# A change to a kernel

A Trainium2 kernel in raw Bass. Each change is traced through the code before it is run; then its result is given, and at the end why.

## The inputs

From the reference program:

~~~python
kernel_name = 'mk_seq_preln_d1_jaxref_r8_e99c20'
~~~

The reference program's inputs, by name, type and shape:

~~~text
L0_attn_hidden_size: float32 [2, 1024, 512]
L0_attn_Wq_c: float32 [192, 512]
L0_attn_bq_c: float32 [192]
L0_attn_Wq_up: float32 [6144, 192]
L0_attn_bq_up: float32 [6144]
L0_attn_Wkv_c: float32 [128, 512]
L0_attn_bkv_c: float32 [128]
L0_attn_Wkv_up: float32 [8192, 64]
L0_attn_bkv_up: float32 [8192]
L0_attn_Wo: float32 [512, 128]
L0_attn_bo: float32 [512]
L0_ffn_k0: bool [512, 512]
L0_ffn_s0: float32 []
L0_ffn_k1: bool [512, 512]
L0_ffn_s1: float32 []
L0_ffn_k2: bool [512, 512]
L0_ffn_s2: float32 []
~~~

## The kernel

This version passes the check below. Parts that the changes do not touch are left out, as marked.

~~~python
from contextlib import ExitStack
from functools import partial
import numpy as np
import concourse.bass as bass
from concourse import mybir
F32 = mybir.dt.float32
F32R = mybir.dt.float32r
F16 = mybir.dt.float16
U8 = mybir.dt.uint8
I32 = mybir.dt.int32
ACT = mybir.ActivationFunctionType
ALU = mybir.AluOpType
AX = mybir.AxisListType
ds = bass.ds
P = 128
NH = 32
NOPE, ROPE, VH = 128, 64, 128
QHEAD = NOPE + ROPE
QL, KVL = 192, 64
QB = QL - P
HID = 512
KT = HID // P
BATCH, SEQ = 2, 1024
TOK = BATCH * SEQ
TT = TOK // P
BLK = 512
NB = TOK // BLK
UN = BLK // P
KEYT = SEQ // P
NG = NB * NH
EPS = 1e-5
SCALE = float(1.0 / np.sqrt(QHEAD))
EXC = round(HID * 0.8)
INH = float(np.float32(-0.8 / (1.0 - 0.8)))
R_WK = QL
R_BK = R_WK + KVL
R_BQ = R_BK + 1
R_QR = R_BQ + 1
R_N = R_QR + 2 * ROPE
HG = 4
LIFT = float(12 * np.log(2.0))
NORM_MAX = 23.0
TINY = 1e-30
def f32(ap):
    return ap.bitcast(F32)
def prepare(nc, dram, keep):
    with ExitStack() as ctx:
        sb = lambda n, s, d=F32: ctx.enter_context(nc.sbuf_tensor(n, s, d))
        ps = lambda n: ctx.enter_context(nc.psum_tensor(n, [P, 512], F32))
        sem = lambda n: ctx.enter_context(nc.semaphore(n))
# ... lines 51 to 94 left out
        W = 66
        B0 = UN * KVL
        REACH, TERM, TOP = 3, 6, 7
# ... lines 98 to 100 left out
        block = ctx.enter_context(nc.Block())
        def turns(eng, head, turn):
            head(0)
            with eng.Fori(0, NB - 1) as n:
                turn(n, n + 1)
            turn(NB - 1, None)
        @block.gpsimd
        def _(pool):
            for free in (emptied, proj_out, latent_low, n_out, split_done, xn_used, xnL_ready, xnL_ready, *split_out):
                pool.sem_inc(free, 1)
            nc.gpsimd.memset(ident[:], 0.0).then_inc(const, 1)
            nc.gpsimd.memset(ones[:], 1.0).then_inc(const, 1)
            nc.gpsimd.memset(eps[:], EPS).then_inc(const, 1)
            nc.gpsimd.memset(scales[:], SCALE).then_inc(const, 1)
            nc.gpsimd.memset(ones_all[:], 1.0).then_inc(const, 1)
            pool.sem_inc(squared, 1)
            pool.wait_ge(const, 5)
            nc.gpsimd.affine_select(out=ident[:], in_=ident[:], compare_op=ALU.not_equal, fill=1.0, base=0,
                                    pattern=[[-1, P]], channel_multiplier=1).then_inc(const, 1)
            pool.wait_ge(wlH_ready, 1)
            pool.wait_ge(xn_ready, UN)
            for j in range(3):
                c = slice(j * P, (j + 1) * P)
                nc.gpsimd.tensor_tensor(wlL[:, :, c], wl[:, :, c], f32(wlH[:, :, c]), ALU.subtract).then_inc(wlL_ready, 1)
            def scale_rope(n, i):
                pool.wait_ge(raw_in[i], 16 * n + 16)
                pool.wait_ge(split_done, 2 * n + i + 1)
                nc.gpsimd.tensor_tensor(full[:, :, :, KVL:P], raw[i][:, :, R_QR:R_N].rearrange("p h (s c) -> p h s c", s=2),
                                        scales[:], ALU.mult).then_inc(rope_done, 1)
            def low_latents(n, which):
                tok = ds(n * BLK, BLK)
                for j in which:
                    src, rows, part = ((kvf, P, "kvT"), (qaf, P, "qa"), (qbf, P, "qb"))[j]
                    pool.wait_ge(proj_out, 3 * n + j + 2)
                    high = keep[part + "H"][0:rows, tok]
                    nc.gpsimd.tensor_tensor(keep[part + "L"][0:rows, tok], src[0:rows, :], high if j == 0 else f32(high),
                                            ALU.subtract).then_inc(latent_low, 1)
            nc.gpsimd.memset(wsum[:], 0.0).then_inc(wsum_clear, 1)
            nc.gpsimd.memset(f32(split[1][:, :, 0, :]), 0.0).then_inc(wsum_clear, 1)
            nc.gpsimd.memset(f32(split[1][0:QB, :, 2, :]), 0.0).then_inc(wsum_clear, 1)
            with pool.Fori(0, NB - 1) as n:
                scale_rope(n, 0)
                low_latents(n, range(3))
                scale_rope(n, 1)
            scale_rope(NB - 1, 0)
            low_latents(NB - 1, (0,))
            scale_rope(NB - 1, 1)
            low_latents(NB - 1, (1, 2))
        @block.sync
        def _(sp):
            def load(g, i):
                sp.dma_start(raw[i][:], dram["raw"][g].rearrange("p (h c) -> p h c", h=HG)).then_inc(raw_in[i], 16)
            def load_x(n):
                sp.wait_ge(x_in, 16 * n)
                sp.dma_start(x_all[:, UN * n:UN * (n + 1), :],
                             dram["x"][n * BLK:(n + 1) * BLK, :].rearrange("(t p) d -> p t d", p=P)).then_inc(x_in, 16)
            def store(g, i):
                sp.dma_start(dram["weff"][g].rearrange("h p c -> p h c"),
                             f32(split[i][:].rearrange("p h t c -> p h (t c)"))).then_inc(split_out[i], 16)
            for half, loaded in enumerate((x_half, x_in)):
                sp.dma_start(x_all[:, 2 * half:2 * half + 2, :],
                             dram["x"][2 * half * P:2 * (half + 1) * P, :].rearrange("(t p) d -> p t d", p=P)).then_inc(loaded, 16)
            sp.dma_start(wl[:], dram["wlT"].rearrange("(k p) c -> p k c", p=P)).then_inc(w_in, 16)
            sp.dma_start(pb[:], dram["pb"]).then_inc(w_in, 16)
            load_x(1)
            load(0, 0)
            load(1, 1)
            sp.dma_start(bqr[P - ROPE:P, :], dram["bqrT"]).then_inc(bias_in, 16)
            load_x(2)
            load_x(3)
            with sp.Fori(0, groups // 2 - 1) as g2:
                for i in range(2):
                    sp.wait_ge(half_done, 4 * g2 + 2 * i + 1)
                    load(2 * g2 + i + 2, i)
                    sp.wait_ge(split_done, 2 * g2 + i + 2)
                    store(2 * g2 + i, i)
            for i in range(2):
                sp.wait_ge(split_done, groups + i)
                store(groups - 2 + i, i)
            for i in range(2):
                sp.wait_ge(split_out[i], 16 * (groups // 2) + 1)
            for i in range(2):
                sp.dma_start(f32(keep["weff"][i][:].rearrange("p t c -> p (t c)")),
                             dram["weff_h"][i]).then_inc(keep["weff_in"][i], 16)
        @block.tensor
        def _(pe):
            mm = nc.tensor.matmul
            def turned(n, tiles):
                for t in tiles:
                    pe.wait_ge(xnL_ready, UN * n + t + 1)
                    pe.wait_ge(xn_ready, UN * n + t + 1)
                    for k in range(KT):
                        last = nc.tensor.transpose(psT[t % 2][:, k * P:(k + 1) * P], xn[:, t, k * P:(k + 1) * P], ident[:])
                    last.then_inc(xn_used, 1)
            def project(n, which):
                if 0 in which:
                    pe.wait_ge(xnL_ready, UN * n + UN + 2)
                    pe.wait_ge(proj_out, 3 * n + 1)
                for j in which:
                    out, c = (psA, psB, psC)[j], slice(j * P, (j + 1) * P)
                    pe.wait_ge(wlL_ready, j + 1)
                    for k in range(KT):
                        mm(out[:], wlH[:, k, c], xnH[:, k, :], start=(k == 0), stop=False)
                        mm(out[:], wlH[:, k, c], xnL[:, k, :], start=False, stop=False)
                        last = mm(out[:], wlL[:, k, c], xnH[:, k, :], start=False, stop=(k == KT - 1))
                    last.then_inc(proj_done, 1)
            def absorb(n, i):
                pe.wait_ge(raw_in[i], 16 * n + 16)
                pe.wait_ge(emptied, 2 * n + i + 1)
                for h in range(HG):
                    right = raw[i][:, h, R_WK:R_WK + W]
                    mm(vA[:, h, :], raw[i][:, h, 0:P], right, start=True, stop=True)
                    last = mm(vB[:, h, :], raw[i][:, h, P:R_BK], right, start=True, stop=True)
                last.then_inc(absorbed, 1)
            def head(n):
                pe.wait_ge(const, 6)
                turned(n, range(UN))
                pe.wait_ge(wabs_ready, 1)
                for k in range(KT):
                    last = mm(psN[:, B0:B0 + 1], wabs[:, k, 0:P], ones[:], start=(k == 0), stop=(k == KT - 1))
                last.then_inc(bound_done, 1)
            def turn_back(n):
                for u in range(UN):
                    last = nc.tensor.transpose(psN[:, u * KVL:(u + 1) * KVL], kvf[0:KVL, u * P:(u + 1) * P], ident[0:KVL, 0:KVL])
                last.then_inc(n_done, 1)
# ... lines 226 to 251 left out
            pe.wait_ge(q_step, 1)
            mm(psA[0:NH, 0:1], bqk[:], ones[:], start=True, stop=True).then_inc(bsum_done, 1)
            banks = (psT[0], psT[1], psE, psF)
            for n in range(NB):
# ... lines 256 to 260 left out
                mm(out, wcBHL[:], keep["qbH"][:, tok], start=False, stop=False)
                mm(out, wcBHL[:], keep["qbL"][:, tok], start=False, stop=True).then_inc(cT_done, 1)
                if n == 1:
                    pe.wait_ge(q_step, REACH)
                    pe.wait_ge(n_out, NB + 1)
                    mm(psN[:, B0 + 1:B0 + 2], ones_all[:], reach[:, 0:1], start=True, stop=True).then_inc(reach_done, 1)
                if n == 2:
                    pe.wait_ge(q_step, TERM)
                    pe.wait_ge(proj_out, 3 * NB)
                    mm(psB[0:1, 0:P], term[:], ident[:], start=True, stop=True).then_inc(term_turned, 1)
            pe.wait_ge(q_step, TOP)
            mm(psN[:, B0 + 2:B0 + 3], ones_all[0:1, :], top[0:1, :], start=True, stop=True).then_inc(top_spread, 1)
            for n in range(NB):
                pe.wait_ge(cT_out, n + 1)
# ... lines 275 to 278 left out
        def _(act):
            def deviation(n):
                act.wait_ge(stats, 2 * UN * n + 2 * UN)
                nc.scalar.activation(std[:], mv[:, :, 1], ACT.Sqrt, bias=eps[:]).then_inc(std_done, 1)
            def read_turned(n, tiles):
                for t in tiles:
                    act.wait_ge(xn_used, UN * n + t + 2)
                    nc.scalar.activation(xnH[:, :, t * P:(t + 1) * P], psT[t % 2][:].rearrange("p (k c) -> p k c", k=KT),
                                         ACT.Copy).then_inc(xnH_ready, 1)
            def read_absorbed(n, i):
                g = 2 * n + i
                act.wait_ge(absorbed, g + 1)
                act.wait_ge(split_done, g + 1)
                heads = ds(g * HG, HG)
                nc.scalar.activation(full[:, :, 0, 0:KVL], vA[:, :, 0:KVL], ACT.Copy, scale=SCALE)
                nc.scalar.activation(full[0:QB, :, 1, 0:KVL], vB[0:QB, :, 0:KVL], ACT.Copy, scale=SCALE)
                nc.scalar.activation(wcA[:, heads], vA[:, :, KVL], ACT.Copy, scale=SCALE)
                nc.scalar.activation(wcB[0:QB, heads], vB[0:QB, :, KVL], ACT.Copy, scale=SCALE)
                nc.scalar.activation(keep["beff"][0:KVL, heads], vB[QB:P, :, KVL + 1], ACT.Copy,
                                     scale=SCALE).then_inc(emptied, 1)
            def head(n):
                act.wait_ge(const, 5)
                nc.scalar.activation(bsum[:], eps[:], ACT.Sqrt)
                deviation(n)
                act.wait_ge(w_in, 32)
                nc.scalar.activation(wlH[:], wl[:], ACT.Copy).then_inc(wlH_ready, 1)
                nc.scalar.activation(wabs[:, :, 0:P], wl[:, :, 0:P], ACT.Abs).then_inc(wabs_ready, 1)
                nc.scalar.activation(pbabs[:], pb[:], ACT.Abs).then_inc(wabs_ready, 1)
                read_turned(n, range(UN))
                nc.scalar.activation(wabs[:, :, P:3 * P], wl[:, :, P:3 * P], ACT.Square).then_inc(wabs_ready, 1)
                act.wait_ge(wsum_clear, 3)
            def squares(g, i):
                act.wait_ge(split_done, g + 2)
                act.wait_ge(squared, 2 * g + 3)
                nc.scalar.activation(junk[0][:], f32(split[i][:, :, 0, :]), ACT.Square,
                                     accum_out=wsum[:, 0, ds(g + 1, 1)]).then_inc(squared, 1)
                nc.scalar.activation(junk[1][0:QB], f32(split[i][0:QB, :, 2, :]), ACT.Square,
                                     accum_out=wsum[0:QB, 1, ds(g + 1, 1)]).then_inc(squared, 1)
            def read_projected(n, which):
                tok = ds(n * BLK, BLK)
                for j in which:
                    out, src, hi = ((kvf, psA, "kvTH"), (qaf, psB, "qaH"), (qbf, psC, "qbH"))[j]
                    act.wait_ge(proj_done, 3 * n + j + 1)
                    if j == 0:
                        act.wait_ge(k_scaled, 1)
                    factor, bias = (scale[:, 0:1], kbias[:, 0:1]) if j == 0 else (1.0, pb[:, j:j + 1])
                    nc.scalar.activation(out[:], src[:], ACT.Identity, bias=bias, scale=factor)
                    nc.scalar.activation(keep[hi][:, tok], src[:], ACT.Identity, bias=bias, scale=factor).then_inc(proj_out, 1)
            def turn(n, nxt):
# ... lines 328 to 339 left out
                else:
# ... lines 341 to 347 left out
                    squares(2 * n + 1, 1)
            turns(act, head, turn)
            act.wait_ge(bsum_done, 1)
            nc.scalar.activation(bsum[0:NH, :], psA[0:NH, 0:1], ACT.Copy).then_inc(bsum_out, 1)
            act.wait_ge(bsum_out, 1)
            act.wait_ge(q_step, 2)
# ... lines 354 to 359 left out
        def _(dve):
            v = nc.vector
            def norm(n):
# ... lines 363 to 377 left out
                for t in range(UN):
                    v.tensor_scalar(xn[:, t, :], rows(t), mv[:, t, 0:1], rstd[:, t:t + 1],
                                    ALU.subtract, ALU.mult).then_inc(xn_ready, 1)
            def low_turned(n, tiles):
                for t in tiles:
                    dve.wait_ge(xnH_ready, UN * n + t + 1)
                    at = (slice(None), slice(None), slice(t * P, (t + 1) * P))
                    v.tensor_tensor(xnL[at], psT[t % 2][:].rearrange("p (k c) -> p k c", k=KT), f32(xnH[at]),
                                    ALU.subtract).then_inc(xnL_ready, 1)
            def split_absorbed(n, i):
                g = 2 * n + i
# ... lines 389 to 399 left out
                dve.wait_ge(half_done, 2 * g + 1)
                v.tensor_tensor(low, full[:, :, 0, :], f32(high), ALU.subtract)
                dve.wait_ge(half_done, 2 * g + 2)
                v.tensor_tensor(split[i][QB:P, :, 2, :], full[0:QB, :, 1, :], f32(split[i][0:QB, :, 2, :]),
                                ALU.subtract).then_inc(split_done, 1)
            def scales_of_latents():
                dve.wait_ge(bound_done, 1)
# ... lines 407 to 423 left out
            def reach_of_queries():
                dve.wait_ge(squared, 2 * groups + 3)
                v.reduce_max(rooted[:, 2:4], wsum[:], AX.X).then_inc(q_step, 1)
                dve.wait_ge(roots_out, 1)
                v.scalar_tensor_tensor(out=bound[:, 1:3], in0=root[:, 0:2], scalar=NORM_MAX, in1=pbabs[:, 1:3],
                                       op0=ALU.mult, op1=ALU.add).then_inc(scale_out, 1)
                dve.wait_ge(scale_out, 3)
                v.tensor_tensor(reach[:, 1:2], root[:, 3:4], bound[:, 2:3], ALU.mult).then_inc(scale_out, 1)
                dve.wait_ge(scale_out, 4)
                v.scalar_tensor_tensor(out=reach[:, 0:1], in0=root[:, 2:3], scalar=bound[:, 1:2], in1=reach[:, 1:2],
                                       op0=ALU.mult, op1=ALU.add).then_inc(q_step, 1)
            def scale_of_queries():
                dve.wait_ge(bias_in, 16)
                v.tensor_scalar(keep["beff"][KVL:P, :], bqr[KVL:P, :], SCALE, None, ALU.mult).then_inc(q_step, 1)
                dve.wait_ge(q_step, 4)
                v.reduce_max(btop[:], keep["beff"][:], AX.X, apply_absolute_value=True).then_inc(q_step, 1)
                dve.wait_ge(q_step, 5)
                dve.wait_ge(reach_done, 1)
# ... lines 442 to 458 left out
            def head(n):
                norm(n)
                low_turned(n, range(UN))
                scales_of_latents()
            def turn(n, nxt):
# ... lines 464 to 471 left out
                if nxt is None:
# ... lines 473 to 477 left out
                    dve.wait_ge(wc_high, 2)
                    v.tensor_tensor(wcAL[:], wcA[:], f32(wcAH[:]), ALU.subtract)
                    v.tensor_tensor(wcBHL[QB:P, :], wcB[0:QB, :], f32(wcBHL[0:QB, :]), ALU.subtract).then_inc(wc_ready, 1)
                dve.wait_ge(n_done, n + 1)
                four = psN[:, 0:UN * KVL].rearrange("p (u c) -> p u c", u=UN)
                kvn = keep["kvn"][:, ds(UN * n, UN), :]
                v.tensor_copy(kvn[:, :, 0:KVL], four).then_inc(n_high, 1)
                dve.wait_ge(n_high, n + 1)
                v.tensor_tensor(kvn[:, :, KVL:P], four, kvn[:, :, 0:KVL], ALU.subtract).then_inc(n_out, 1)
            turns(dve, head, turn)
            reach_of_queries()
            scale_of_queries()
            dve.wait_ge(c_done, 1)
            v.tensor_copy(keep["c_all"][:].rearrange("p (n h u) -> p n u h", n=NB, h=NH),
                          psA[:].rearrange("p (n u h) -> p n u h", n=NB, h=NH)).then_inc(c_ready, 1)
            dve.wait_ge(c_ready, 1)
            v.scalar_tensor_tensor(out=keep["c_lift"][:], in0=keep["c_all"][:], scalar=LIFT, in1=keep["c_all"][:],
                                   op0=ALU.add, op1=ALU.subtract)
SLOTS = 3
def attention(nc, dram, keep):
    with ExitStack() as ctx:
        sb = lambda n, s, d=F32: ctx.enter_context(nc.sbuf_tensor(n, s, d))
        sem = lambda n: ctx.enter_context(nc.semaphore(n))
        weff, weff_in = keep["weff"], keep["weff_in"]
        wv = [sb(f"wv{i}", [P, VH]) for i in range(2)]
        wvH, wvL = keep["wvH"], keep["wvL"]
        qef = [sb(f"qef{i}", [P, BLK]) for i in range(2)]
        qeH = [sb(f"qeH{i}", [P, BLK], F16) for i in range(3)]
        qeL = [sb(f"qeL{i}", [P, BLK], F16) for i in range(3)]
        halves = [sb(f"halves{i}", [P, 2, SEQ], F16) for i in range(UN)]
        PT = [sb(f"PT{i}", [P, 2 * KEYT, BLK], F16) for i in range(2)]
        prob0 = sb("prob0", [P, SEQ])
        wvs = sb("wv_scaled", [KVL, VH])
        onorm, onormH, onormL = (keep[n] for n in ("onorm", "onormH", "onormL"))
        row = [sb(f"recip_row{i}", [P, BLK]) for i in range(2)]
        mx, shift, rs, recip = (sb(n, [P, 2 * UN]) for n in ("mx", "shift", "rs", "recip"))
        row1, one2, sized = sb("row1", [P, KT, 2]), sb("one2", [P, 2]), sb("sized", [P, 2])
        bv, ones = sb("bv", [NH, VH]), sb("ones_row", [NH, BLK])
        unit = sb("unit_tile", [P, VH])
        S = ctx.enter_context(nc.psum_tensor("S", [P, SLOTS, SEQ], F32))
        O = ctx.enter_context(nc.psum_tensor("O", [P, BLK], F32))
        V = ctx.enter_context(nc.psum_tensor("V", [P, BLK], F32))
        wv_in = [sem(f"wv_in{i}") for i in range(2)]
        turned = [sem(f"turned{i}") for i in range(UN)]
        weff_next = [sem(f"weff_next{i}") for i in range(2)]
        names = ("bv_in", "ones_set", "scores_ready", "max_ready", "shift_ready", "probs_ready",
                 "high_out", "low_out", "low0_out", "recip_ready", "row_filled", "pv_done", "onorm_ready", "wv_done", "vsum_out",
                 "wv_split", "onorm_high", "onorm_low", "ffn_in", "row_ready", "bo_added", "projected0", "summed0",
                 "stats0", "std0_done", "rstd0_done", "sign_ready", "q_filled", "q_high", "q_copied", "q_low", "row_out")
        (bv_in, ones_set, scores_ready, max_ready, shift_ready, probs_ready, high_out, low_out, low0_out,
         recip_ready, row_filled, pv_done, onorm_ready, wv_done, vsum_out,
         wv_split, onorm_high, onorm_low, ffn_in, row_ready, bo_added, projected0, summed0,
         stats0, std0_done, rstd0_done, sign_ready, q_filled, q_high, q_copied, q_low, row_out) = (sem(n) for n in names)
        ident = keep["ident"]
        projection = [V[:]] * (UN - 1) + [S[:, 0, 0:BLK]]
        block = ctx.enter_context(nc.Block())
        def steps(eng, body, after=2):
            for g in range(NG):
                body(g, g // NH, g % NH, g % 2)
            for g in range(NG, NG + after):
                body(g, NB, g - NG, g % 2)
        def exists(g):
            return 0 <= g < NG
        def lows(t):
            return (UN - 1) * (t // UN) + t % UN
        def turns(g, par):
            return g // 2 + 1
        @block.sync
        def _(sp):
            sp.dma_start(bv[:], dram["bv"]).then_inc(bv_in, 16)
            sp.dma_start(keep["x0"][:], dram["x"][0:BLK, :].rearrange("(t p) d -> p t d", p=P)).then_inc(ffn_in, 16)
            sp.dma_start(keep["wo"][:], dram["woT"]).then_inc(ffn_in, 16)
            sp.dma_start(keep["bo"][:], dram["bo"].partition_broadcast(P)).then_inc(ffn_in, 16)
            for j in range(3):
                sp.dma_start(keep["flags"][:, j], dram[f"k{j}"].rearrange("(k p) n -> p k n", p=P)).then_inc(ffn_in, 16)
                sp.dma_start(keep["sc"][:, j:j + 1], dram[f"s{j}"].partition_broadcast(P)).then_inc(ffn_in, 16)
            def turn(g, u, par):
                if u:
                    sp.wait_ge(low_out, lows(UN * g + u))
                else:
                    sp.wait_ge(low0_out, g + 1)
                sp.dma_start(PT[par][:, :, u * P:(u + 1) * P], halves[u][:].rearrange("p t s -> p (t s)"),
                             transpose=True).then_inc(turned[u], 16)
            def body(g, b, h, par):
                if exists(g):
                    if g >= 2:
                        sp.wait_ge(pv_done, g - 1)
                    for u in range(UN):
                        turn(g, u, par)
            steps(sp, body, after=0)
        @block.gpsimd
        def _(pool):
            copied = sem("wv_copied")
            nc.gpsimd.memset(ones[:], 1.0).then_inc(ones_set, 1)
            nc.gpsimd.memset(unit[:], 1.0).then_inc(ones_set, 1)
            pool.wait_ge(ones_set, 2)
            nc.gpsimd.tensor_scalar(unit[:], unit[:], keep["inv"][:], None, ALU.mult).then_inc(ones_set, 1)
            pool.wait_ge(ones_set, 3)
            row, row2 = keep["row"], keep["row2"]
            def rows():
                nc.gpsimd.memset(keep["eps4"][:], EPS)
                nc.gpsimd.memset(row[:], 1.0).then_inc(row_ready, 1)
                pool.wait_ge(row_ready, 1)
                nc.gpsimd.affine_select(out=row[:], in_=row[:], compare_op=ALU.is_ge, fill=INH, base=EXC - 1,
                                        pattern=[[-P, KT]], channel_multiplier=-1).then_inc(row_ready, 1)
                pool.wait_ge(row_ready, 2)
                nc.gpsimd.tensor_scalar(row2[:, :, 0], row[:], 2.0, None, ALU.mult).then_inc(row_ready, 1)
                nc.gpsimd.tensor_scalar(row2[:, :, 1], row[:], -1.0, None, ALU.mult).then_inc(row_ready, 1)
            def signed_rows():
                pool.wait_ge(sign_ready, 2)
                pool.wait_ge(row_ready, 4)
                nc.gpsimd.tensor_scalar(row1[:], row2[:], keep["sign"][:, 1:2], None, ALU.mult).then_inc(row_ready, 1)
                pool.wait_ge(row_ready, 5)
                nc.gpsimd.tensor_scalar(row1[:], row1[:], 2.0 ** -8, None, ALU.mult).then_inc(row_ready, 1)
                nc.gpsimd.tensor_scalar(one2[:, 0:1], keep["sign"][:, 0:1], 2.0, None, ALU.mult).then_inc(row_ready, 1)
                nc.gpsimd.tensor_scalar(one2[:, 1:2], keep["sign"][:, 0:1], -1.0, None, ALU.mult).then_inc(row_ready, 1)
            def weights(j, k):
                pool.wait_ge(row_ready, 8)
                twice, minus = ((one2[:, 0:1], one2[:, 1:2]), (row1[:, k, 0:1], row1[:, k, 1:2]),
                                (row2[:, k, 0:1], row2[:, k, 1:2]))[j]
                nc.gpsimd.tensor_scalar(keep[f"w{j}"][:, k, :], keep["flags"][:, j, k, :], twice, minus, ALU.mult, ALU.add)
            def biased(t):
                nc.gpsimd.tensor_tensor(keep["x0"][:, t, :], keep["x0"][:, t, :], keep["bo"][:], ALU.add).then_inc(bo_added, 1)
            ahead = {20 + t: partial(biased, t) for t in range(UN)} | {28: rows, 36: signed_rows}
            ahead |= {40 + 2 * (KT * j + k): partial(weights, j, k) for j in range(3) for k in range(KT)}
            def split_q(k):
                pool.wait_ge(q_copied, k + 1)
                nc.gpsimd.tensor_copy(qeH[k % 3][:], qef[k % 2][:]).then_inc(q_high, 1)
                pool.wait_ge(q_high, k + 1)
                nc.gpsimd.tensor_tensor(qeL[k % 3][:], qef[k % 2][:], qeH[k % 3][:], ALU.subtract).then_inc(q_low, 1)
            def load_weights(k):
                pool.wait_ge(q_filled, k - 1)
                pool.dma_start(f32(weff[k % 2][:].rearrange("p t c -> p (t c)")),
                               dram["weff_h"][k % NH]).then_inc(weff_next[k % 2], 16)
            load_weights(2)
            split_q(0)
            split_q(1)
            def body(g, b, h, par):
                if exists(g - 2) and exists(g - 1):
                    pool.wait_ge(onorm_ready, g - 1)
                    if g >= 3:
                        pool.wait_ge(wv_done, g - 2)
                    nc.gpsimd.tensor_copy(onormH[:], onorm[:]).then_inc(onorm_high, 1)
                    pool.wait_ge(onorm_high, g - 1)
                    nc.gpsimd.tensor_tensor(onormL[:], onorm[0:KVL, :], f32(onormH[0:KVL, :]), ALU.subtract).then_inc(onorm_low, 1)
                if exists(g):
                    pool.wait_ge(high_out, UN * g + 1)
                    nc.gpsimd.tensor_tensor(halves[0][:, 1, :], prob0[:], halves[0][:, 0, :], ALU.subtract).then_inc(low0_out, 1)
                    if g >= 2:
                        pool.wait_ge(wv_split, g - 1)
                    pool.dma_start(wv[par][:], dram["wv"][h]).then_inc(wv_in[par], 16)
                if exists(g + 3):
                    load_weights(g + 3)
                if exists(g - 1):
                    i = 1 - par
                    if g >= 3:
                        pool.wait_ge(wv_done, g - 2)
                    pool.wait_ge(wv_in[i], 16 * turns(g - 1, i))
                    nc.gpsimd.tensor_tensor(wvH[i][:], wv[i][:], unit[:], ALU.mult).then_inc(copied, 1)
                    nc.gpsimd.tensor_tensor(wvs[:], wv[i][0:KVL, :], unit[0:KVL, :], ALU.mult).then_inc(copied, 1)
                    pool.wait_ge(copied, 2 * g)
                    nc.gpsimd.tensor_tensor(wvL[i][:], wvs[:], f32(wvH[i][0:KVL, :]), ALU.subtract).then_inc(wv_split, 1)
                if exists(g + 2):
                    split_q(g + 2)
                if g in ahead:
                    pool.wait_ge(ffn_in, 16 * 9)
                    ahead[g]()
            steps(pool, body)
        @block.tensor
        def _(pe):
            mm = nc.tensor.matmul
            def project_queries(nxt):
# ... lines 650 to 655 left out
                w = weff[i]
                mm(O[:], w[:, 0, :], keep["qaH"][:, tok], start=True, stop=False)
                mm(O[:], w[:, 0, :], keep["qaL"][:, tok], start=False, stop=False)
                mm(O[:], w[:, 1, :], keep["qaH"][:, tok], start=False, stop=False)
                mm(O[:], w[:, 2, :], keep["qbH"][:, tok], start=False, stop=False)
                mm(O[:], w[:, 2, :], keep["qbL"][:, tok], start=False, stop=True).then_inc(q_filled, 1)
            project_queries(0)
            for _ in range(8):
                mm(S[:, SLOTS - 1, 0:BLK], keep["kvTH"][:, 0:P], keep["kvTH"][:, 0:BLK], start=True, stop=True)
            pe.wait_ge(q_copied, 1)
            project_queries(1)
            def body(g, b, h, par):
                on = exists(g)
                batch = (g - 2) // NH // 2
                def scores(u):
                    t = UN * g + u
                    if u == 0:
                        pe.wait_ge(q_low, g + 1)
                    if t >= SLOTS and (t - SLOTS) % UN:
                        pe.wait_ge(low_out, lows(t - SLOTS))
                    elif t >= SLOTS:
                        pe.wait_ge(probs_ready, t - SLOTS + 1)
                    q = slice(u * P, (u + 1) * P)
                    for c in range(2):
                        keys = slice((b // 2) * SEQ + c * BLK, (b // 2) * SEQ + (c + 1) * BLK)
                        out = S[:, t % SLOTS, c * BLK:(c + 1) * BLK]
                        mm(out, qeH[g % 3][:, q], keep["kvTH"][:, keys], start=True, stop=False)
                        mm(out, qeH[g % 3][:, q], keep["kvTL"][:, keys], start=False, stop=False)
                        last = mm(out, qeL[g % 3][:, q], keep["kvTH"][:, keys], start=False, stop=True)
                    last.then_inc(scores_ready, 1)
                def values():
                    pe.wait_ge(row_out, g - 1)
                    if not on:
                        pe.wait_ge(onorm_ready, g - 2)
                    for u in range(UN):
                        pe.wait_ge(turned[u], 16 * (g - 1))
                    for kt in range(KEYT):
                        mm(O[:], keep["kvn"][:, batch * KEYT + kt, :], PT[par][:, kt, :], start=(kt == 0), stop=False)
                    for kt in range(KEYT):
                        half = slice(kt % 2 * KVL, (kt % 2 + 1) * KVL)
                        last = mm(O[half, :], keep["kvn"][:, batch * KEYT + kt, 0:KVL], PT[par][:, KEYT + kt, :],
                                  start=False, stop=(kt >= KEYT - 2))
                    last.then_inc(pv_done, 1)
                def output():
                    pe.wait_ge(wv_split, g - 1)
                    pe.wait_ge(onorm_high, g - 1)
                    pe.wait_ge(onorm_low, g - 1)
                    mm(V[:], wvH[par][:], onormH[:], start=False, stop=False)
                    mm(V[:], wvH[par][0:KVL, :], onormL[:], start=False, stop=False)
                    mm(V[:], wvL[par][:], onormH[0:KVL, :], start=False, stop=h == (1 if on else 0)).then_inc(wv_done, 1)
                def project_tile(t):
                    mm(projection[t], keep["vsum"][:, t * P:(t + 1) * P], keep["wo"][:], start=True,
                       stop=True).then_inc(projected0, 1)
                def repeat_row(k, out):
                    pe.wait_ge(recip_ready, k + 1)
                    for u in range(UN):
                        at = k % 2 * UN + u
                        last = nc.tensor.transpose(out[:, u * P:(u + 1) * P], recip[:, at:at + 1].broadcast_to((P, P)), ident[:])
                    last.then_inc(row_filled, 1)
# ... lines 715 to 724 left out
                if g == NG:
                    pe.wait_ge(low_out, lows(UN * NG - 2))
                    project_tile(UN - 1)
                if exists(g - 2):
# ... lines 729 to 731 left out
                if on:
# ... lines 733 to 744 left out
                    if h == 2:
                        if b:
                            pe.wait_ge(summed0, b)
                        else:
                            pe.wait_ge(bv_in, 16)
                            pe.wait_ge(ones_set, 1)
                        mm(V[:], bv[:], ones[:], start=True, stop=False)
                if exists(g - 2) and exists(g - 1):
                    output()
            steps(pe, body)
        @block.scalar
        def _(act):
            def copy_q(nxt):
                h, i = nxt % NH, nxt % 2
                act.wait_ge(q_filled, nxt + 1)
                if nxt >= 2:
                    act.wait_ge(q_low, nxt - 1)
                bias, factor = keep["beff"][:, h:h + 1], keep["qscale"][:, 0:1]
                nc.scalar.activation(qef[i][:], O[:], ACT.Identity, bias=bias, scale=factor).then_inc(q_copied, 1)
            nc.scalar.activation(rs[:, 0:1], keep["unscale"][:], ACT.Exp)
            copy_q(0)
            copy_q(1)
            def body(g, b, h, par):
                def probabilities(u):
                    return prob0[:] if u == 0 else S[:, (UN * g + u) % SLOTS, :]
                def exp(u):
                    t, col = UN * g + u, par * UN + u
                    act.wait_ge(shift_ready, t + 1)
                    if g and u == 0:
                        act.wait_ge(low0_out, g)
                    nc.scalar.activation(probabilities(u), S[:, t % SLOTS, :], ACT.Exp, bias=shift[:, col:col + 1],
                                         scale=keep["unscale"][:, 0:1],
                                         accum_out=rs[:, col:col + 1]).then_inc(probs_ready, 1)
                def high(u):
                    t = UN * g + u
                    act.wait_ge(probs_ready, t + 1)
                    if g:
                        act.wait_ge(turned[u], 16 * g)
                    nc.scalar.activation(halves[u][:, 0, :], probabilities(u), ACT.Copy).then_inc(high_out, 1)
                def copy_row(out):
                    act.wait_ge(row_filled, g)
                    if g >= 3:
                        act.wait_ge(onorm_ready, g - 2)
                    nc.scalar.activation(row[1 - par][:], out, ACT.Copy).then_inc(row_out, 1)
                if exists(g):
                    for u in range(UN):
                        if u == 3 and exists(g + 2):
                            copy_q(g + 2)
                        exp(u)
                        if u == 3 and exists(g - 1):
                            copy_row(O[:])
                        high(u)
                if g == NG:
                    copy_row(S[:, 2, 0:BLK])
                    act.wait_ge(row_ready, 1)
                    act.wait_ge(stats0, 2 * UN)
                    nc.scalar.activation(keep["std0"][:], keep["mv0"][:, :, 1], ACT.Sqrt,
                                         bias=keep["eps4"][:]).then_inc(std0_done, 1)
            steps(act, body)
        @block.vector
        def _(dve):
            v = nc.vector
            def low(t):
                u = t % UN
                dve.wait_ge(high_out, t + 1)
                v.tensor_tensor(halves[u][:, 1, :], S[:, t % SLOTS, :], halves[u][:, 0, :], ALU.subtract).then_inc(low_out, 1)
            def body(g, b, h, par):
                on, one = exists(g), exists(g - 1)
                def maximum(u):
                    col, t = par * UN + u, UN * g + u
                    dve.wait_ge(scores_ready, t + 1)
                    v.reduce_max(mx[:, col:col + 1], S[:, t % SLOTS, :], AX.X, negate=True).then_inc(max_ready, 1)
                def shifted(u):
                    col = par * UN + u
                    at = slice(g * UN + u, g * UN + u + 1)
                    dve.wait_ge(max_ready, 4 * g + u + 1)
                    v.tensor_scalar(shift[:, col:col + 1], mx[:, col:col + 1], keep["unscale"][:, 0:1],
                                    keep["c_lift"][:, at], ALU.mult, ALU.add).then_inc(shift_ready, 1)
                def add_projection(t):
                    dve.wait_ge(bo_added, t + 1)
                    dve.wait_ge(projected0, t + 1)
                    v.tensor_tensor(keep["x0"][:, t, :], projection[t], keep["x0"][:, t, :], ALU.add).then_inc(summed0, 1)
                def statistics(t):
                    dve.wait_ge(summed0, t + 1)
                    v.bn_stats(keep["st0"][:, t, :], keep["x0"][:, t, :]).then_inc(stats0, 1)
# ... lines 830 to 842 left out
                def reciprocals():
                    dve.wait_ge(probs_ready, UN * g)
                    if g >= 3:
                        dve.wait_ge(row_filled, g - 2)
                    v.reciprocal(recip[:, (1 - par) * UN:(2 - par) * UN],
                                 rs[:, (1 - par) * UN:(2 - par) * UN]).then_inc(recip_ready, 1)
                def normalized():
                    dve.wait_ge(pv_done, g - 1)
                    dve.wait_ge(row_out, g - 1)
                    if g >= 3:
                        dve.wait_ge(onorm_low, g - 2)
                    v.tensor_tensor(onorm[:], O[:], row[par][:], ALU.mult).then_inc(onorm_ready, 1)
                if on:
                    for u in range(UN):
# ... lines 857 to 884 left out
                if g == NG:
# ... lines 886 to 888 left out
                    for t in range(UN):
                        v.tensor_scalar(keep["xn2"][:, t, :], keep["x0"][:, t, :], keep["mv0"][:, t, 0:1],
                                        keep["rstd0"][:, t:t + 1], ALU.subtract, ALU.mult)
                if g == NG + 1:
                    normalized()
# ... lines 894 to 896 left out
def feed_forward(nc, dram, keep):
    with ExitStack() as ctx:
        sb = lambda n, s, d=F32: ctx.enter_context(nc.sbuf_tensor(n, s, d))
        ps = lambda n: ctx.enter_context(nc.psum_tensor(n, [P, 512], F32))
        sem = lambda n: ctx.enter_context(nc.semaphore(n))
# ... lines 902 to 907 left out
        st, mv, std, rstd = sb("st4", [P, UN, 6]), sb("mv4", [P, UN, 2]), sb("std4", [P, UN]), sb("rstd4", [P, UN])
        aH = [sb(f"aH{i}", [P, KT, BLK], F16) for i in range(3)]
        aL = [sb(f"aL{i}", [P, KT, BLK], F16) for i in range(3)]
        L = [ps(f"L{i}") for i in range(4)]
        C = [ps(f"C{i}") for i in range(4)]
        x_in = [sem(f"x1_in{n}") for n in range(NB)]
        stored = [sem(f"stored{i}") for i in range(2)]
        names = ("projected", "turned", "layers_done", "last_high", "x_bo", "summed", "stats", "std4_done", "rstd4_done",
                 "normed", "high_in", "split_in", "relu_done", "split_h", "y_done", "last_ready", "last_low",
                 "last_out", "last_added")
        (projected, turned, layers_done, last_high, x_bo, summed, stats, std_done, rstd_done, normed, high_in, split_in,
         relu_done, split_h, y_done, last_ready, last_low, last_out, last_added) = (sem(n) for n in names)
        ident = keep["ident"]
        block = ctx.enter_context(nc.Block())
        def tokens(n, t):
            return x0[:, t, :] if n == 0 else x1[:, UN * (n - 1) + t, :]
        @block.sync
        def _(sp):
            for n in range(1, NB):
                sp.dma_start(x1[:, UN * (n - 1):UN * n, :],
                             dram["x"][n * BLK:(n + 1) * BLK, :].rearrange("(t p) d -> p t d", p=P)).then_inc(x_in[n], 16)
            for n in range(NB - 1):
                sp.wait_ge(y_done, UN * n + UN)
                sp.dma_start(dram["out"][n * BLK:(n + 1) * BLK, :].rearrange("(t p) d -> p t d", p=P),
                             y[n % 2][:]).then_inc(stored[n % 2], 16)
            for t in range(UN):
                sp.wait_ge(y_done, UN * (NB - 1) + t + 1)
                sp.dma_start(dram["out"][(UN * (NB - 1) + t) * P:(UN * (NB - 1) + t + 1) * P, :],
                             y[(NB - 1) % 2][:, t, :]).then_inc(stored[1], 16)
            sp.wait_ge(stored[0], 16 * 2)
            sp.wait_ge(stored[1], 16 * (1 + UN))
        @block.gpsimd
        def _(pool):
            nc.gpsimd.tensor_copy(onormH[:], onorm[:]).then_inc(last_high, 1)
            pool.wait_ge(last_high, 1)
            nc.gpsimd.tensor_tensor(onormL[:], onorm[0:KVL, :], f32(onormH[0:KVL, :]), ALU.subtract).then_inc(last_low, 1)
            for n in range(1, NB):
                pool.wait_ge(x_in[n], 16)
                if n > 1:
                    pool.wait_ge(normed, UN * (n - 1))
                for t in range(UN):
                    nc.gpsimd.tensor_tensor(tokens(n, t), tokens(n, t), bo[:], ALU.add).then_inc(x_bo, 1)
        @block.tensor
        def _(pe):
            mm = nc.tensor.matmul
            def last_output():
                pe.wait_ge(split_in, KT)
                pe.wait_ge(last_high, 1)
                pe.wait_ge(last_low, 1)
                mm(C[UN - 1][:], wvH[:], onormH[:], start=True, stop=False)
                mm(C[UN - 1][:], wvH[0:KVL, :], onormL[:], start=False, stop=False)
                mm(C[UN - 1][:], wvL[:], onormH[0:KVL, :], start=False, stop=True).then_inc(last_out, 1)
            def project(n):
                for t in range(UN):
                    if n == 1 and t == UN - 1:
                        pe.wait_ge(last_added, 1)
                    pe.wait_ge(split_in, KT * n)
                    tok = slice(n * BLK + t * P, n * BLK + (t + 1) * P)
                    mm(C[t][:], vsum[:, tok], wo[:], start=True, stop=True).then_inc(projected, 1)
            def turn(n):
                if n:
                    pe.wait_ge(summed, UN * n)
                    pe.wait_ge(normed, UN * n)
                for k in range(KT):
                    for t in range(UN):
                        last = nc.tensor.transpose(C[k][:, t * P:(t + 1) * P], xn2[:, t, k * P:(k + 1) * P], ident[:])
                    last.then_inc(turned, 1)
            def hidden(n, layer, ready, base):
                for m in range(KT):
                    cols = slice(m * P, (m + 1) * P)
                    if layer == 0 and n:
                        pe.wait_ge(y_done, UN * (n - 1) + m + 1)
                    for k in range(KT):
                        if m == 0:
                            pe.wait_ge(ready, base + k + 1)
                        mm(L[m][:], w[layer][:, k, cols], aH[layer][:, k, :], start=(k == 0), stop=False)
                        last = mm(L[m][:], w[layer][:, k, cols], aL[layer][:, k, :], start=False, stop=(k == KT - 1))
                    last.then_inc(layers_done, 1)
            def output(n):
                for t in range(UN):
                    tok = slice(t * P, (t + 1) * P)
                    for k in range(KT):
                        if t == 0:
                            pe.wait_ge(split_h, 2 * KT * n + KT + k + 1)
                        mm(L[t][:], aH[2][:, k, tok], w[2][:, k, :], start=(k == 0), stop=False)
                        last = mm(L[t][:], aL[2][:, k, tok], w[2][:, k, :], start=False, stop=(k == KT - 1))
                    last.then_inc(layers_done, 1)
            turn(0)
            for n in range(NB):
                hidden(n, 0, split_in, KT * n)
                if n == 0:
                    last_output()
                if n + 1 < NB:
                    project(n + 1)
                hidden(n, 1, split_h, 2 * KT * n)
                if n + 1 < NB:
                    turn(n + 1)
                output(n)
        @block.scalar
        def _(act):
            def deviation(n):
                act.wait_ge(stats, 2 * UN * n)
                nc.scalar.activation(std[:], mv[:, :, 1], ACT.Sqrt, bias=eps[:]).then_inc(std_done, 1)
            def high(n):
                for k in range(KT):
                    act.wait_ge(turned, KT * n + k + 1)
                    if n:
                        act.wait_ge(layers_done, 3 * KT * (n - 1) + KT)
                    nc.scalar.activation(aH[0][:, k, :], C[k][:], ACT.Copy).then_inc(high_in, 1)
            def relu(n, layer):
                for m in range(KT):
                    act.wait_ge(layers_done, 3 * KT * n + layer * KT + m + 1)
                    nc.scalar.activation(aH[layer + 1][:, m, :], L[m][:], ACT.Relu).then_inc(relu_done, 1)
            high(0)
            for n in range(NB):
                relu(n, 0)
                if n + 1 < NB:
                    deviation(n + 1)
                relu(n, 1)
                if n + 1 < NB:
                    high(n + 1)
        @block.vector
        def _(dve):
            v = nc.vector
            def norm(n):
                for t in range(UN):
                    dve.wait_ge(x_bo, UN * (n - 1) + t + 1)
                    dve.wait_ge(projected, UN * (n - 1) + t + 1)
                    v.tensor_tensor(tokens(n, t), C[t][:], tokens(n, t), ALU.add).then_inc(summed, 1)
                for t in range(UN):
                    dve.wait_ge(summed, UN * (n - 1) + t + 1)
                    v.bn_stats(st[:, t, :], tokens(n, t)).then_inc(stats, 1)
                for t in range(UN):
                    dve.wait_ge(stats, 2 * UN * (n - 1) + t + 1)
                    v.bn_aggr(mv[:, t, :], st[:, t, :]).then_inc(stats, 1)
                dve.wait_ge(std_done, n)
                v.reciprocal(rstd[:], std[:]).then_inc(rstd_done, 1)
                dve.wait_ge(rstd_done, n)
                for t in range(UN):
                    v.tensor_scalar(xn2[:, t, :], tokens(n, t), mv[:, t, 0:1], rstd[:, t:t + 1],
                                    ALU.subtract, ALU.mult).then_inc(normed, 1)
            def low(n):
                for k in range(KT):
                    dve.wait_ge(high_in, KT * n + k + 1)
                    v.tensor_tensor(aL[0][:, k, :], C[k][:], aH[0][:, k, :], ALU.subtract).then_inc(split_in, 1)
            def split(n, layer):
                for m in range(KT):
                    dve.wait_ge(relu_done, 2 * KT * n + layer * KT + m + 1)
                    v.scalar_tensor_tensor(out=aL[layer + 1][:, m, :], in0=L[m][:], scalar=0.0, in1=aH[layer + 1][:, m, :],
                                           op0=ALU.max, op1=ALU.subtract).then_inc(split_h, 1)
            low(0)
            for n in range(NB):
                split(n, 0)
                if n == 0:
                    last = vsum[:, (NB - 1) * BLK:NB * BLK]
                    dve.wait_ge(last_out, 1)
                    v.tensor_tensor(last, C[UN - 1][:], last, ALU.add).then_inc(last_added, 1)
                if n + 1 < NB:
                    norm(n + 1)
                split(n, 1)
                if n + 1 < NB:
                    low(n + 1)
                if n > 1:
                    dve.wait_ge(stored[n % 2], 16)
                for t in range(UN):
                    dve.wait_ge(layers_done, 3 * KT * n + 2 * KT + t + 1)
                    v.scalar_tensor_tensor(out=y[n % 2][:, t, :], in0=L[t][:], scalar=factor[:, 0:1], in1=tokens(n, t),
                                           op0=ALU.mult, op1=ALU.add).then_inc(y_done, 1)
def layer(nc, dram):
    with ExitStack() as ctx:
        sb = lambda n, s, d=F32: ctx.enter_context(nc.sbuf_tensor(n, s, d))
        keep = {
# ... lines 1080 to 1084 left out
            "weff_in": [ctx.enter_context(nc.semaphore(f"weff_in{i}")) for i in range(2)],
# ... lines 1086 to 1127 left out
def kernel(**inputs):
# ... lines 1129 to 1132 left out
    dram = {n: nc.dram_tensor("in_" + n, v.shape, mybir.dt.from_np(v.dtype), kind="ExternalInput").ap()
            for n, v in arrays.items()}
    dram["out"] = nc.dram_tensor("out", (TOK, HID), F32, kind="ExternalOutput").ap()
    dram["weff"] = nc.dram_tensor("weff_scratch", (NH // HG, HG, P, 3 * P), F32, kind="Internal").ap()
# ... lines 1137 to 1141 left out
~~~

## The check

Each version is built for the chip and then run in the instruction-level simulator with its race detector on. The run must end, and the outputs must be finite and agree with the reference within bounds. A version can fail by a data race, a semaphore race, a deadlock, NaN or inf, wrong values, a read of memory that it has not written, or a refusal by the build. The simulator fills memory that was never written with NaN and refuses most reads of bytes that still belong to an earlier tile.

## Change 1, to the kernel above

~~~diff
--- before.py
+++ after.py
@@ -494,6 +494,7 @@
             v.scalar_tensor_tensor(out=keep["c_lift"][:], in0=keep["c_all"][:], scalar=LIFT, in1=keep["c_all"][:],
                                    op0=ALU.add, op1=ALU.subtract)
 SLOTS = 3
+HB = 7
 def attention(nc, dram, keep):
     with ExitStack() as ctx:
         sb = lambda n, s, d=F32: ctx.enter_context(nc.sbuf_tensor(n, s, d))
@@ -504,7 +505,7 @@
         qef = [sb(f"qef{i}", [P, BLK]) for i in range(2)]
         qeH = [sb(f"qeH{i}", [P, BLK], F16) for i in range(3)]
         qeL = [sb(f"qeL{i}", [P, BLK], F16) for i in range(3)]
-        halves = [sb(f"halves{i}", [P, 2, SEQ], F16) for i in range(UN)]
+        halves = [sb(f"halves{i}", [P, 2, SEQ], F16) for i in range(HB)]
         PT = [sb(f"PT{i}", [P, 2 * KEYT, BLK], F16) for i in range(2)]
         prob0 = sb("prob0", [P, SEQ])
         wvs = sb("wv_scaled", [KVL, VH])
@@ -556,7 +557,7 @@
                     sp.wait_ge(low_out, lows(UN * g + u))
                 else:
                     sp.wait_ge(low0_out, g + 1)
-                sp.dma_start(PT[par][:, :, u * P:(u + 1) * P], halves[u][:].rearrange("p t s -> p (t s)"),
+                sp.dma_start(PT[par][:, :, u * P:(u + 1) * P], halves[(UN * g + u) % HB][:].rearrange("p t s -> p (t s)"),
                              transpose=True).then_inc(turned[u], 16)
             def body(g, b, h, par):
                 if exists(g):
@@ -622,7 +623,8 @@
                     nc.gpsimd.tensor_tensor(onormL[:], onorm[0:KVL, :], f32(onormH[0:KVL, :]), ALU.subtract).then_inc(onorm_low, 1)
                 if exists(g):
                     pool.wait_ge(high_out, UN * g + 1)
-                    nc.gpsimd.tensor_tensor(halves[0][:, 1, :], prob0[:], halves[0][:, 0, :], ALU.subtract).then_inc(low0_out, 1)
+                    own = halves[UN * g % HB]
+                    nc.gpsimd.tensor_tensor(own[:, 1, :], prob0[:], own[:, 0, :], ALU.subtract).then_inc(low0_out, 1)
                     if g >= 2:
                         pool.wait_ge(wv_split, g - 1)
                     pool.dma_start(wv[par][:], dram["wv"][h]).then_inc(wv_in[par], 16)
@@ -778,9 +780,9 @@
                 def high(u):
                     t = UN * g + u
                     act.wait_ge(probs_ready, t + 1)
-                    if g:
-                        act.wait_ge(turned[u], 16 * g)
-                    nc.scalar.activation(halves[u][:, 0, :], probabilities(u), ACT.Copy).then_inc(high_out, 1)
+                    if t >= HB:
+                        act.wait_ge(turned[(t - HB) % UN], 16 * ((t - HB) // UN + 1))
+                    nc.scalar.activation(halves[t % HB][:, 0, :], probabilities(u), ACT.Copy).then_inc(high_out, 1)
                 def copy_row(out):
                     act.wait_ge(row_filled, g)
                     if g >= 3:
@@ -805,9 +807,8 @@
         def _(dve):
             v = nc.vector
             def low(t):
-                u = t % UN
                 dve.wait_ge(high_out, t + 1)
-                v.tensor_tensor(halves[u][:, 1, :], S[:, t % SLOTS, :], halves[u][:, 0, :], ALU.subtract).then_inc(low_out, 1)
+                v.tensor_tensor(halves[t % HB][:, 1, :], S[:, t % SLOTS, :], halves[t % HB][:, 0, :], ALU.subtract).then_inc(low_out, 1)
             def body(g, b, h, par):
                 on, one = exists(g), exists(g - 1)
                 def maximum(u):
~~~

### Trace

1. The diff, in order.
 - `HB = 7` is a new module constant.
 - `halves` grows from UN = 4 to 7 tiles of `[P, 2, SEQ]` F16, 4096 bytes per partition each.
 - The sync queue's transpose reads `halves[(UN * g + u) % HB]`. It still increments `turned[u]` by 16, one of four semaphores.
 - Pool's low half for u = 0 uses `own = halves[UN * g % HB]`.
 - Activation's `high(u)` writes `halves[t % HB]`. Its wait changes from `turned[u] >= 16 * g` to `turned[(t - HB) % UN] >= 16 * ((t - HB) // UN + 1)`, applied only for t >= 7.
 - Vector's `low(t)` indexes `t % HB`.

2. Space. Growth is 3 * 4096 = 12288 bytes per partition.
 - The printed SBUF tensors of `attention` come to about 84.6 thousand bytes: halves 28672, PT 32768, qef 4096, qeH and qeL 6144, prob0 4096, row 4096, and smaller ones.
 - The `keep` declarations are left out, in `layer`, so the whole total cannot be formed. Sizes inferred from use (the q halves, x0, vsum, xn2, weights, flags) are about 109 thousand bytes.
 - That points to roughly 194 thousand against the about 208 KiB the Trainium skill's SBUF page leaves after scratch. No printed line shows an overflow.

3. Do all engines agree on the tile? For t = 4g+u the indices are as follows.
 - t = 0: tile 0 in ACT, Pool and sync.
 - t = 6: tile 6 in ACT, DVE and sync.
 - t = 7 (g = 1, u = 3): tile 0.
 - t = 8 (g = 2, u = 0): tile 1, and Pool has 8 % 7 = 1.
 - The last tile is t = 255 (NG = 128): 255 % 7 = 3 on every engine.
 Every tile's high half is written before `high_out`, and its low half before `low_out` or `low0_out`, which the sync queue waits for. Dtypes and shapes are unchanged, so each operand stays legal.

4. Does the new ACT wait name the previous user of the tile?
 - t = 7: previous user 0, wait `turned[0] >= 16`.
 - t = 8: previous user 1, wait `turned[1] >= 16`.
 - t = 11: previous user 4 (g = 1, u = 0), wait `turned[0] >= 32`.
 - t = 255: previous user 248 (g = 62, u = 0), wait `turned[0] >= 1008`, which is 16 * 63.
 The counting is right as arithmetic. Whether the count stands for that particular transfer is a separate question, for step 6. A correction to the last trip: NG = NB * NH = 4 * 32 = 128, so the last t is 511. 511 % 7 = 0, and the previous user is 504 (g = 126, u = 0), with wait `turned[0] >= 2032`, which is 16 * 127. All engines use tile 0 for t = 511, so the agreement of step 3 stands with this index.

5. Can the waits form a cycle? `high(t)` needs the transpose of t-7, at most one head back. That transpose needs its own low half and `pv_done >= g - 1` for its own g, meaning `values` of two heads before it. At t = 11 the chain is transpose 4, low half of 4, high(4), which has no turned wait. In the steady state each of these dependencies points at the same or an earlier tile. The PE body's order is partly left out, but nothing printed makes an earlier tile wait on a later one.

6. Each `turned[u]` is incremented by one transfer per head. In the code before the change, `if g: act.wait_ge(turned[u], 16 * g)` preceded the high write of head g. Transfer (g, u) waits for that tile's low half, so transfer (g-1, u) had wholly completed before (g, u) was issued. At most one transfer per semaphore was in flight. Does anything still hold that order?
 - g = 0: sync issues (0,0) after `low0_out >= 1`, then (0,1), (0,2) and (0,3).
 - g = 1: `if g >= 2` skips the `pv_done` wait. Transfer (1,0) waits for `low0_out >= 2`, which comes from Pool after `high_out >= 5`. High(4) now has no turned wait, as 4 < 7. Its other waits are `probs_ready >= 5` and, through exp, `shift_ready` and `low0_out >= 1`. None of them follows the completion of transfer (0,0).
 - Scores of t = 4 wait for `probs_ready` or `low_out` of t-3, and `q_low`; they do not wait for a transpose either. The first `values` runs in body 2.
 So (0,0) and (1,0) may both be in flight, both adding to `turned[0]`.

7. Does the shared sync queue order them? The Trainium skill's DMA page says completion is not FIFO per issuing engine. It also says that when two DMAs in flight share one semaphore, a wait for the earlier can pass on the later one's engine increments; it asks for one semaphore per in-flight slot. The queue therefore does not close the question.

8. Which wait meets the mixed count first? At t = 7 ACT runs `wait_ge(turned[0], 16)`, intending transfer (0,0) before overwriting `halves[0]`. Transfer (1,0) can have been issued by then, since it needs only t = 4. Some of the 16 may come from (1,0) while an engine of (0,0) is still reading `halves[0]`. PE's body 2 has the same trouble: `turned[u] >= 16` for each u, intended for head 0, while (1,u) may be adding. That `values` would then read `PT[0]` with part of it not landed.

9. Does `pv_done` repair later heads? For head g, `pv_done >= g - 1` follows `values` of body g, which waits `turned[u] >= 16 * (g - 1)`: heads 0 to g-2.
 - Middle trip, g = 10: before (10,0) is issued, heads through 8 are covered, and head 9 is not.
 - High(40) waits for tile 33, which is (8,1). That is also not head 9 on `turned[0]`.
 - High(43) waits for tile 36, (9,0), with `turned[0] >= 160`. It comes after (10,0) may already have been issued.
 - At g = 127 the same gap exists against head 126.
 The overlap is allowed on every head from 1 onward.

10. The removed wait's other duties. The PT buffers are protected against overwrite by `pv_done`, prob0 by `low0_out`, and the S slots by `low_out` and `probs_ready`. None of these relied on the turned wait for its own memory.

11. Weighing. Indices, legality and progress hold, and space shows no overflow. The fault is that two successive transposes on one `turned[u]` are no longer ordered, while ACT and PE wait for intermediate totals. It appears first around head 1, at the `turned[0] >= 16` wait of t = 7. The data hazards on `halves[0]` and PT follow only from that ambiguous count, so the semaphore race is expected to be reported first. If simulated transfers happened to be treated as ordered, the version would give correct values; that is the smaller possibility.

Verdict before the run: it fails with a semaphore race (chance of passing: 12 in 100).

### Result

The version failed with a semaphore race.

~~~text
SemaphoreRace: Activation (I-13818) waits for semaphore $155 turned0 >= 16, which can be met by SP (I-1025) (incremented it to 16) and also by SP (I-1033) (incremented it to 32): on hardware the wait may pass after either.
~~~

## Trying a fix

Steps 6 and 8 found it: Activation I-13818 is the wait of t = 7 on `turned0 >= 16`; SP I-1025 is transfer (0,0), reaching 16, and SP I-1033 is (1,0), reaching 32. One semaphore per `halves` tile, also for PE's waits in `values`, restores one transfer in flight per count.

~~~diff
--- before.py
+++ after.py
@@ -520,5 +520,5 @@
         V = ctx.enter_context(nc.psum_tensor("V", [P, BLK], F32))
         wv_in = [sem(f"wv_in{i}") for i in range(2)]
-        turned = [sem(f"turned{i}") for i in range(UN)]
+        turned = [sem(f"turned{i}") for i in range(HB)]
         weff_next = [sem(f"weff_next{i}") for i in range(2)]
         names = ("bv_in", "ones_set", "scores_ready", "max_ready", "shift_ready", "probs_ready",
@@ -559,5 +559,5 @@
                     sp.wait_ge(low0_out, g + 1)
                 sp.dma_start(PT[par][:, :, u * P:(u + 1) * P], halves[(UN * g + u) % HB][:].rearrange("p t s -> p (t s)"),
-                             transpose=True).then_inc(turned[u], 16)
+                             transpose=True).then_inc(turned[(UN * g + u) % HB], 16)
             def body(g, b, h, par):
                 if exists(g):
@@ -691,5 +691,5 @@
                         pe.wait_ge(onorm_ready, g - 2)
                     for u in range(UN):
-                        pe.wait_ge(turned[u], 16 * (g - 1))
+                        pe.wait_ge(turned[(UN * (g - 2) + u) % HB], 16 * ((UN * (g - 2) + u) // HB + 1))
                     for kt in range(KEYT):
                         mm(O[:], keep["kvn"][:, batch * KEYT + kt, :], PT[par][:, kt, :], start=(kt == 0), stop=False)
@@ -782,5 +782,5 @@
                     act.wait_ge(probs_ready, t + 1)
                     if t >= HB:
-                        act.wait_ge(turned[(t - HB) % UN], 16 * ((t - HB) // UN + 1))
+                        act.wait_ge(turned[t % HB], 16 * (t // HB))
                     nc.scalar.activation(halves[t % HB][:, 0, :], probabilities(u), ACT.Copy).then_inc(high_out, 1)
                 def copy_row(out):
~~~

Transfer t + 7 follows `high(t + 7)`, whose wait counts transfer t on the same semaphore, so its increments come after those that either Activation or PE counts. The last Activation wait, t = 511, is `turned[0] >= 1168`, from 73 earlier transfers. Three more semaphores are needed, and $155 leaves likely room below 256. A left-out use of `turned`, or an order that the old wait gave silently, is the remaining risk and looks small. Chance of passing: 91 in 100.

The patched version passed the check.

The pass confirms that seven semaphores, used by tile, free the check of the race, and that the build takes three more; the patched version was not run on a chip. It cures the fault and adds no new wait: `high(t + 7)` already had to await transfer t for the tile. No overlap and no part of the change is given up. The PE hunk was not tested alone. No left-out use of `turned` showed a fault.

## Why change 1 failed

The deciding rule is the Trainium skill's DMA page: completion is not FIFO per issuing engine, and a wait meant for one of two transfers in flight on one semaphore can pass on increments of the other. Before the change, `if g: act.wait_ge(turned[u], 16 * g)` stood before head g's high half and kept two transfers off one count. On a chip, Activation could overwrite `halves[0]` under its transpose, and PE could read `PT[0]` early (not run); that page reports stale reads from such sharing.

The trace in hindsight. The forecast was right. Step 6 decided it by showing that nothing holds (1,0) behind (0,0); steps 7 and 8 supplied the rule and the exact wait at t = 7.

Two steps contain a false statement. Step 3: "The last tile is t = 255"; NG = 128 gives t = 511, tile 0, as step 4 corrected. Step 5: "at most one head back"; t - 7 lies two heads back for u = 0, 1, 2 (t = 8 needs tile 1 of head 0) and one head back only for u = 3.

Step 2's `keep` total rested on left-out lines; since both versions with seven tiles reached the check, space is settled. The pass settles the cycle doubt of step 5 for the patched version only. The PE ambiguity of step 8 is absent from the patched version: its waits in `values` count by tile, and transfer t + 7 is issued after transfer t has been counted.

To carry over. When a wait on DMA completion is removed or relaxed, check whether it also ordered two transfers that increment the same semaphore. For every wait for at least a count of DMA completions, each increment that it does not count must be ordered after the wait or after the increments that it counts. Where neither order holds, separate semaphores or a restored order are needed; transfers that are all counted by every wait on their semaphore may share it.
